# A change to a kernel

A Trainium2 kernel in raw Bass. Each change is traced through the code before it is run; then its result is given, and at the end why.

## The inputs

The reference program's inputs, by name, type and shape:

~~~text
x: float32 [64, 32, 256]
ctx_1024: float32 [64, 257, 128]
mask_BxS2_bf1: bool [64, 257]
L0_xattn_Wq: float32 [256, 2048]
L0_xattn_Wk: float32 [128, 1024]
L0_xattn_Wv: float32 [128, 1024]
L0_xattn_Wo: float32 [2048, 256]
L0_attn_Wqkv_w: float32 [768, 256]
L0_attn_Wqkv_b: float32 [768]
L0_attn_out_w: float32 [256, 256]
L0_attn_out_b: float32 [256]
L0_ffn_router_w: float32 [64, 256]
L0_ffn_w_gate: float32 [64, 256, 96]
L0_ffn_w_up: float32 [64, 256, 96]
L0_ffn_w_down: float32 [64, 96, 256]
L1_xattn_Wq: float32 [256, 2048]
L1_xattn_Wk: float32 [128, 2048]
L1_xattn_Wv: float32 [128, 2048]
L1_xattn_Wo: float32 [2048, 256]
L1_xattn_gq: float32 [128]
L1_xattn_gk: float32 [128]
L1_attn_wq_codes: float32 [256, 2048]
L1_attn_wq_scales: float32 [8, 2048]
L1_attn_bq: float32 [2048]
L1_attn_wk_codes: float32 [256, 2048]
L1_attn_wk_scales: float32 [8, 2048]
L1_attn_bk: float32 [2048]
L1_attn_wv_codes: float32 [256, 2048]
L1_attn_wv_scales: float32 [8, 2048]
L1_attn_bv: float32 [2048]
L1_attn_wo_codes: float32 [2048, 256]
L1_attn_wo_scales: float32 [64, 256]
L1_attn_bo: float32 [256]
L1_ffn_gate_w: float32 [256, 8]
L1_ffn_fc1_w: float32 [8, 256, 256]
L1_ffn_fc1_b: float32 [8, 256]
L1_ffn_fc2_w: float32 [8, 256, 256]
L1_ffn_fc2_b: float32 [8, 256]
L1_ffn_alpha: float32 [8]
~~~

## The kernel

This version passes the check below. Parts that the changes do not touch are left out, as marked.

~~~python
from contextlib import ExitStack
import concourse.bass as bass
from concourse import mybir
ALU = mybir.AluOpType
ACT = mybir.ActivationFunctionType
F32 = mybir.dt.float32
U32 = mybir.dt.uint32
AX_X = mybir.AxisListType.X
P = 128
B, T, D = 64, 32, 256
S2, DC = 257, 128
H, HD = 16, 128
KVH = 8
AH, AD = 16, 16
E0, K0, F0, CAP = 64, 8, 96, 64
# ... lines 16 to 19 left out
NT = B * T // P
BT = P // T
KEYS = B * S2
LN_EPS = 1e-5
SCALE = float(HD) ** -0.5
SLOTS = E0 * CAP
# ... lines 26 to 29 left out
PAIR = S2 + (S2 - 1) // P * DC
NOWHERE = SLOTS
DENSE = 2
RT = NT - DENSE
# ... lines 34 to 41 left out
    def __init__(self, eng, sem, base=0, passed=None):
        self.eng, self.sem, self.base, self.passed, self.n = eng, sem, base, passed, 0
# ... lines 44 to 49 left out
def apart(eng, passed):
    eng.sem_inc(passed, 1)
# ... lines 52 to 75 left out
class Scope:
    def __init__(self, nc, ctx, name):
        self.nc, self.ctx, self.name, self.began = nc, ctx, name, False
    def sb(self, name, shape, dt=F32):
        return self.ctx.enter_context(self.nc.sbuf_tensor(f"{self.name}_{name}", shape, dt))
    def ps(self, name, shape=(P, 512), dt=F32):
        return self.ctx.enter_context(self.nc.psum_tensor(f"{self.name}_{name}_ps", list(shape), dt))
    def sem(self, name):
        if not self.began:
            SIDES.next_stage()
            self.began = True
        return self.ctx.enter_context(self.nc.semaphore(f"{self.name}_{name}", num=SIDES.take()))
    def pool_dma_sem(self, name):
        return self.nc.alloc_semaphore(name=f"{self.name}_{name}", num=SIDES.take_kept())
    def block(self):
# ... lines 91 to 125 stand in the diff
                for c in range(NC):
                    pe.transpose(ps[:, c * P:(c + 1) * P], wq[:, c, h * HD:(h + 1) * HD], ident[:, :])
                pe.transpose(ps[:, 2 * P:3 * P], wk[:, kv], ident[:, :])
                pe.transpose(ps[:, 3 * P:4 * P], wv[:, kv], ident[:, :]).then_inc(turned, 1)
# ... lines 130 to 144 left out
        def _(dve):
            dve.memset(x_sb[:, NT:, :], 0.0).then_inc(padded, 1)
            dve.wait_ge(padded, 1)
            for h in range(H):
                dve.wait_ge(turned, h + 1)
                if h > 1:
                    dve.wait_ge(multiplied, h - 1)
# ... lines 152 to 157 stand in the diff
                act.wait_ge(multiplied, h + 1)
                act.activation(folded[:, h, :], prod_ps[h % 2][:, 0:FOLDED], ACT.Copy).then_inc(kept, 1)
        @block.gpsimd
        def _(pool):
            pool.memset(ident[:, :], 0.0).then_inc(zeroed, 1)
# ... lines 163 to 168 stand in the diff
class KeyNorms:
    NQ = H * HD // 512
    HQ = H // NQ
    PAIR = 2
    def __init__(self, sc, ident, ctxT, wk, stats, sums, rk_dram, chunks, banks=NQ, spans=(), groups=()):
        self.ident, self.ctxT, self.wk, self.stats, self.sums, self.rk_dram = ident, ctxT, wk, stats, sums, rk_dram
        self.order = {c: n for n, c in enumerate(chunks)}
# ... lines 176 to 227 left out
    def keep(self, act, j):
# ... lines 229 to 233 left out
        act.activation(self.rkT[:, j % 2, 0:n], self.rk_ps[0:H, 0:n], ACT.Copy).then_inc(self.rk_kept, 1)
    def stat(self, dve, c, q):
        n, m = self.rows(c), self.order[c] * self.NQ + q
        dve.wait_ge(self.keyed, m + 1)
        for p in range(self.HQ // self.PAIR):
            heads = slice(p * self.PAIR * HD, (p + 1) * self.PAIR * HD)
# ... lines 240 to 242 left out
    def begin_dve(self, dve):
        dve.memset(self.eps[:, :], LN_EPS).then_inc(self.eps_set, 1)
# ... lines 245 to 286 left out
def cross_attention(nc, I, layer, x_sb, ident, ctxT, folded, spare, rk_dram, last_cols, pairs, slots_all=None,
                    weights_all=None, slot_out=None, after=None, head=None, slot_rows=None, held=None):
    with ExitStack() as ctx:
        sc = Scope(nc, ctx, f"xa{layer}")
        G = 2
        NB = G * BT
        R = H * T // P
# ... lines 294 to 297 left out
        HP = H // 2
        RING, SCALES = (8, 4) if layer else (4, 2)
        ROWS = 8
        CTX_AHEAD = 4
        EARLY, EXP_AHEAD = 2, 4
        SR, AHEAD, ROWS_AT_ONCE = (10, 6, 2) if layer else (8, 4, 1)
        KB = S2 // P
        LAG = 3
        LOADS = 16 if layer else 32
# ... lines 307 to 316 stand in the diff
        if layer == 0:
            keys = sc.sb("keys", [P, RING, KB, DC])
        else:
            pair = sc.sb("pair", [P, RING, PAIR])
            columns, keys = pair[:, :, 0:S2], pair[:, :, S2:PAIR].rearrange("p n (k d) -> p n k d", k=KB)
        probs = sc.sb("probs", [P, SR, S2])
        top = sc.sb("top", [P, SR])
        total, share = sc.sb("total", [P, SR]), sc.sb("share", [P, SR])
        probsT = sc.sb("probsT", [P, 2, KB, H * T])
        mixT = sc.sb("mixT", [P, H, N])
        last_ctx = last_cols if layer else sc.sb("last_ctx", [P, B])
        if layer == 0:
            mask = sc.sb("mask", [P, B, S2], mybir.dt.uint8)
            mask_rows, any_row = sc.sb("mask_rows", [B, S2], mybir.dt.uint8), sc.sb("any_row", [B, 1])
            any_diag, ones, any_key = sc.sb("any_diag", [B, B]), sc.sb("ones", [B, P]), sc.sb("any_key", [P, B])
# ... lines 332 to 338 stand in the diff
            row_scale = sc.sb("row_scale", [P, NB, R])
            key_scale = key_scales(ctxT)
            shift = sc.sb("shift", [P, SR])
            places = sc.sb("places", [P, G, K0], U32)
            got = next_rows(ctxT)
# ... lines 344 to 346 left out
        misc_ps = [sc.ps(f"misc{n}") for n in range(2)]
# ... lines 348 to 361 left out
        dve_chain, pool_chain = sc.sem("dve_chain"), sc.sem("pool_chain")
        var_ready, rstd_ready, normed = sc.sem("var_ready"), sc.sem("rstd_ready"), sc.sem("normed")
        x_turned, xnT_ready = sc.sem("x_turned"), sc.sem("xnT_ready")
        q_made, q_kept_act, q_kept_dve = sc.sem("q_made"), sc.sem("q_kept_act"), sc.sem("q_kept_dve")
        plain_made, plain_kept, plain_squared, q_kept = (sc.sem(n) for n in ("plain_made", "plain_kept", "plain_squared", "q_kept"))
        summed, sums_flipped, rows_ready = sc.sem("summed"), sc.sem("sums_flipped"), sc.sem("rows_ready")
# ... lines 368 to 376 left out
        def _(sp):
            sc.clear_next(sp)
            if layer == 0:
                sp.dma_start(mask_rows[:, :], I["mask_BxS2_bf1"]).then_inc(rows_loaded, 16)
                sp.dma_start(last_rows[:, :], ctx_in[:, KB * P, :]).then_inc(last_loaded, 16)
                sp.dma_start(mask[:, 0:NB, :], I["mask_BxS2_bf1"][0:NB, :].partition_broadcast(P)).then_inc(pre_loaded, 16)
                for b in range(ROWS):
# ... lines 384 to 389 stand in the diff
                    to = pairs[bass.ds(item, 1), :, :].rearrange("a p n -> p (a n)")
                    sp.dma_start(to[:, 0:S2], ctxT[:, bass.ds(item * S2, S2)]).then_inc(columns_stored, 16)
                    sp.wait_ge(keys_ready, item + 1)
                    sp.dma_start(to[:, S2:PAIR], keys[:, b % RING, :, :].rearrange("p k d -> p (k d)")).then_inc(keys_stored[b % RING], 16)
                CLEARS = 2
                zeros = x_sb[:, NT:, :].rearrange("p a d -> p (a d)")
                parts = slot_rows.rearrange("(n p r) d -> n p (r d)", p=P, r=2)
                assert SLOTS == ITERS * CLEARS * 2 * P
                def clear(n):
                    sp.dma_start(parts[bass.ds(n, 1), :, :].rearrange("a p d -> p (a d)"), zeros).then_inc(cleared, 16)
# ... lines 400 to 414 left out
                sp.dma_start(slot_out[SLOTS:SLOTS + 1, :], x_sb[0:1, NT, :]).then_inc(cleared, 16)
                w_rows, out_rows = held_weights(held)
                sp.dma_start(w_rows, I["L0_attn_Wqkv_w"].rearrange("(c p) d -> p c d", p=P)).then_inc(next_loaded, 16)
                sp.dma_start(out_rows, I["L0_attn_out_w"].rearrange("(c p) d -> p c d", p=P)).then_inc(next_loaded, 16)
                sp.wait_ge(columns_stored, 16 * B)
                sp.wait_ge(cleared, 16 * (ITERS * CLEARS + 1))
                sp.wait_ge(next_loaded, 32)
# ... lines 422 to 442 left out
            sp.wait_ge(plain_made, ITERS * HP)
# ... lines 444 to 452 left out
        def _(pe):
            def turn_x(g):
                pe.wait_ge(normed, g * G + G)
                if not isinstance(g, int) or g > 0:
                    pe.wait_ge(added, (g - 1) * G)
                for t in range(G):
                    for c in range(NC):
                        ins = pe.transpose(misc_ps[0][:, c * N + t * P:c * N + (t + 1) * P],
                                           xn[:, t, c * P:(c + 1) * P], ident[:, :])
# ... lines 462 to 468 stand in the diff
                        ins = pe.matmul(misc_ps[hp % 2][:, j * N:(j + 1) * N], wq[:, c, h * HD:(h + 1) * HD], xnT[:, c, :],
                                        start=(c == 0), stop=(c == NC - 1))
                ins.then_inc(plain_made, 1)
            def turn_queries(g, hp):
                pe.wait_ge(plain_kept, g * HP + hp + 1)
                if hp >= 2:
                    pe.wait_ge(q_kept, g * HP + hp - 1)
                else:
                    pe.wait_ge(weighed, g * ST + PRE)
                for j in range(2):
                    ins = pe.matmul(score_ps[hp % 2][:, j * N:(j + 1) * N], folded[:, 2 * hp + j, 0:P], plain[:, hp % 2, j, :],
                                    start=True, stop=True)
                ins.then_inc(q_made, 1)
            def sum_squares(g, r):
                pe.wait_ge(plain_squared, g * HP + 2 * r + 2)
                if r < 2:
                    pe.wait_ge(turned_kept, g * ST)
                for j in range(HR):
                    pe.matmul(probsT_ps[r % 2][j * T:(j + 1) * T, r // 2 * N:(r // 2 + 1) * N], ones[:, :], squares[:, r % 2 * H // 2 + 2 * j:r % 2 * H // 2 + 2 * j + 2, :],
                              start=True, stop=True).then_inc(summed, 1)
            def all_queries(g, behind):
                plain_queries(g, 0)
                for hp in range(HP):
                    if hp + 1 < HP:
# ... lines 493 to 497 left out
            def turn_ctx(i, b):
                at, half = b % ROWS, b % 2
                pe.wait_ge(keys_loaded[at], (i * (NB // ROWS) + b // ROWS) * 32 + 32)
# ... lines 501 to 505 left out
            def queries(g, hp):
                if hp == 1 and not isinstance(g, int):
                    pe.wait_ge(ctx_kept, g * NB + CTX_AHEAD)
                if hp >= 2:
                    pe.wait_ge(q_kept_dve if hp % 2 else q_kept_act, g * (HP // 2) + hp // 2)
# ... lines 511 to 514 left out
                ins.then_inc(q_made, 1)
            def score(i, s):
# ... lines 517 to 523 left out
                pe.matmul(score_ps[s % 2][:, 0:S2], qT[:, b, r * HR:(r + 1) * HR, :].rearrange("p h t -> p (h t)"),
                          columns[:, b % RING, :] if layer else ctxT[:, bass.ds((i * NB + b) * S2, S2)], start=True, stop=True).then_inc(scored, 1)
# ... lines 526 to 531 left out
            def mix(i, m):
                b, half, k = m // (2 * KB), m // KB % 2, m % KB
                if k == 0:
                    pe.wait_ge(turned_kept, i * ST + (b * R + (half + 1) * (R // 2)))
# ... lines 536 to 539 left out
                cols = slice(half * (H * T // 2), (half + 1) * (H * T // 2))
# ... lines 541 to 544 left out
            def project(i, t, heads):
                if heads.start == 0:
                    pe.wait_ge(mix_kept, i * NB + (t + 1) * BT)
# ... lines 548 to 552 left out
            def queries_kept(g):
                if layer == 1:
                    pe.wait_ge(q_kept, g * HP + HP)
                    return
                pe.wait_ge(q_kept_act, g * (HP // 2) + HP // 2)
                pe.wait_ge(q_kept_dve, g * (HP // 2) + HP // 2)
            def iteration(i, last):
                if layer == 1:
                    pe.wait_ge(sums_flipped, i * R + R)
# ... lines 562 to 584 left out
                else:
# ... lines 586 to 588 left out
                    pe.wait_ge(q_kept_act, (i + 1) * (HP // 2) + HP // 2)
# ... lines 590 to 598 left out
            pe.sem_inc(mixed, RING)
# ... lines 600 to 615 left out
            if layer == 0:
                pe.wait_ge(any_ready, 2)
                pe.wait_ge(ones_set, 1)
                pe.matmul(misc_ps[1][:, 0:B], ones[:, :], any_diag[:, :], start=True, stop=True).then_inc(any_spread, 1)
# ... lines 620 to 627 left out
        @block.scalar
        def _(act):
            def keep_xnT(g):
# ... lines 631 to 652 stand in the diff
            def keep_queries(g, hp):
                act.wait_ge(q_made, g * HP + hp + 1)
                act.activation(qT[:, :, 2 * hp:2 * hp + 2, :].rearrange("p b h t -> p h b t"),
                               misc_ps[0][:, :].rearrange("p (h b t) -> p h b t", h=2, t=T), ACT.Copy
                               ).then_inc(q_kept_act, 1)
            def exp(i, s):
                b, col = s // R, slice(s % SR, s % SR + 1)
# ... lines 660 to 662 left out
                else:
                    act.wait_ge(shifted, i * (ST // ROWS_AT_ONCE) + s // ROWS_AT_ONCE + 1)
# ... lines 665 to 720 left out
            with act.Fori(0, ITERS - 1) as i:
                iteration(i, False)
            iteration(ITERS - 1, True)
        @block.vector
# ... lines 725 to 731 stand in the diff
                link(ins, alone=True)
                for t in range(G):
                    ins = dve.bn_aggr(mv[:, t, :], stats[:, t, :])
                ins.then_inc(var_ready, 1)
            def normalize(g):
                dve.wait_ge(rstd_ready, g + 1)
                dve.wait_ge(x_turned, g)
# ... lines 739 to 750 stand in the diff
                    dve.wait_ge(rows_ready, g * R + r - 1)
                dve.transpose(flips[:, r % 2, :, :], probsT_ps[r % 2][:, r // 2 * N:(r // 2 + 1) * N].rearrange("p (b t) -> p b t", t=T)
# ... lines 753 to 766 stand in the diff
                    dve.tensor_copy(qT[:, :, 2 * hp:2 * hp + 2, :].rearrange("p b h t -> p h b t"),
                                    misc_ps[1][:, :].rearrange("p (h b t) -> p h b t", h=2, t=T)).then_inc(q_kept_dve, 1)
            def weigh(i, s):
                b, r = s // R, s % R
                col = slice(s % SR, s % SR + 1)
# ... lines 772 to 781 left out
                dve.wait_ge(turned, i * ST + max(s - SR + 1, 0))
# ... lines 783 to 786 left out
            def shift_rows(i, first):
                b, r, cols = first // R, first % R, slice(first % SR, first % SR + ROWS_AT_ONCE)
                dve.wait_ge(weighed, i * ST + (first + ROWS_AT_ONCE + PRE))
# ... lines 790 to 798 left out
            def share_out(i, first, link):
                dve.wait_ge(exped, i * ST + (first + ROWS_AT_ONCE))
                cols = slice(first % SR, first % SR + ROWS_AT_ONCE)
# ... lines 802 to 805 left out
            def add(i, t):
                dve.wait_ge(projected, i * G + t + 1)
                tile = x_sb[:, bass.ds(i * G + t, 1), :].rearrange("p a d -> p (a d)")
                dve.tensor_tensor(tile, tile, misc_ps[t][:, 0:D], ALU.add).then_inc(added, 1)
            def take(j, n):
                t, k = n % G, n // G
                tile = x_sb[:, bass.ds((j + 1) * G + t, 1), :].rearrange("p a d -> p (a d)")
                if n == 0:
                    dve.wait_ge(gathered, j * (16 * G * K0) + 16 * K0)
                if k:
                    dve.wait_ge(taken[t], j * K0 + k)
                dve.scalar_tensor_tensor(out=tile, in0=got[:, t, k, :], scalar=weights_all[:, bass.ds(((j + 1) * G + t) * K0 + k, 1)],
                                         in1=tile, op0=ALU.mult, op1=ALU.add).then_inc(taken[t], 1)
            def all_taken(j):
                for t in range(G):
                    dve.wait_ge(taken[t], j * K0 + K0)
# ... lines 822 to 827 left out
            def iteration(i, last, more):
                link = Chain(dve, dve_chain, i * LINKS + FIRST, passed)
                for s in range(ST):
                    if s % ROWS_AT_ONCE == 0:
                        if EXP_AHEAD <= s + EARLY < ST:
                            share_out(i, s + EARLY, link)
                        if s + AHEAD < ST:
                            weigh_rows(i, s + AHEAD)
                    if layer == 0 and s % R == 3 and not (last and s // R + CTX_AHEAD >= NB):
                        keep_ctx(i, s // R + CTX_AHEAD)
                    if not last:
# ... lines 839 to 844 stand in the diff
                if not last:
                    keep_queries(i + 1, more)
                    for s in range(0, AHEAD, ROWS_AT_ONCE):
                        weigh_rows(i + 1, s)
                    for s in range(0, EXP_AHEAD, ROWS_AT_ONCE):
                        share_out(i + 1, s, link)
                    assert link.n == LINKS, link.n
                for t in range(G):
                    add(i, t)
# ... lines 854 to 867 stand in the diff
                dve.wait_ge(any_ready, 1)
                dve.tensor_scalar(any_diag[:, :], ident[0:B, 0:B], any_row[:, 0:1], None, ALU.mult).then_inc(any_ready, 1)
            keep_queries(0, layer == 1)
            if layer == 0:
                dve.wait_ge(last_turned, 1)
                dve.tensor_copy(last_cols[:, :], score_ps[0][:, 0:B])
# ... lines 874 to 879 left out
                dve.tensor_copy(any_key[:, :], misc_ps[1][:, 0:B]).then_inc(any_ready, 1)
# ... lines 881 to 894 left out
        def _(pool):
            LINKS = 1 + NB if layer == 0 else 1 + R
            FIRST = 1 if layer == 0 else 1 + R
            def norm_scale(g, link):
                pool.wait_ge(var_ready, g + 1)
                apart(pool, pool_passed)
                link(pool.tensor_scalar(rstd[:, :], mv[:, :, 1], LN_EPS, None, ALU.add))
                pool.tensor_tensor(rstd[:, :], rstd[:, :], minus_half[:, 0:G], ALU.pow).then_inc(rstd_ready, 1)
# ... lines 903 to 917 left out
            def row_scales(g, link):
                for r in range(R):
                    pool.wait_ge(sums_flipped, g * R + r + 1)
                    apart(pool, pool_passed)
                    link(pool.tensor_scalar(row_scale[:, :, r], flips[:, r % 2, :, 0], LN_EPS * HD, None, ALU.add))
                    pool.tensor_tensor(row_scale[:, :, r], row_scale[:, :, r], minus_half[:, 0:NB], ALU.pow).then_inc(rows_ready, 1)
                pool.wait_ge(rows_ready, (g + 1) * R)
                apart(pool, pool_passed)
            def iteration(i, last, more):
# ... lines 927 to 942 left out
                if layer == 1 and not last:
                    if more:
                        pool.wait_ge(gathered, i * (16 * G * K0) + 16 * K0 * (1 + G))
                    row_scales(i + 1, link)
                assert last or link.n == LINKS, link.n
            def next_places(g):
                if not isinstance(g, int) or g > 1:
                    for t in range(G):
                        pool.wait_ge(taken[t], (g - 1) * K0)
# ... lines 952 to 955 left out
            def gather(rows):
                for n in rows:
                    t, k = n // K0, n % K0
                    pool.indirect_dma_start(out=got[:, t, k, :], out_offset=None, in_=slot_out,
                                            in_offset=bass.IndirectOffsetOnAxis(ap=places[:, t, k:k + 1], axis=0),
                                            bounds_check=SLOTS, oob_is_err=False).then_inc(gathered, 16)
# ... lines 962 to 973 stand in the diff
                gather(range(K0, G * K0))
                pool.wait_ge(gathered, 16 * K0)
            if layer == 0:
                for n in range(RING):
                    pool.sem_inc(keys_stored[n], 16)
# ... lines 979 to 988 left out
            if layer == 1:
                pool.wait_ge(gathered, (ITERS - 2) * (16 * G * K0) + 16 * K0)
def next_rows(ctxT):
    return ctxT[:, 2 * SA_WEIGHT:2 * SA_WEIGHT + 2 * K0 * D].rearrange("p (g k d) -> p g k d", g=2, k=K0)
def key_scales(ctxT):
    R = H * T // P
    return ctxT[:, 3 * SA_WEIGHT:3 * SA_WEIGHT + 4 * R * S2].rearrange("p (n r s) -> p n r s", n=4, r=R)
def row_stats(dve, x_tile, stats, mv, link):
    link(dve.bn_stats(stats[:, :], x_tile), alone=True)
    return dve.bn_aggr(mv[:, :], stats[:, :])
# ... lines 999 to 1003 left out
def self_attention(nc, I, x_sb, ident, folded, wk_next, router):
    with ExitStack() as ctx:
        sc = Scope(nc, ctx, "sa0")
# ... lines 1007 to 1011 left out
        stats, mv, rstd, minus_half = sc.sb("stats", [P, 6]), sc.sb("mv", [P, 2]), sc.sb("rstd", [P, 1]), sc.sb("minus_half", [P, 1])
        xn, xnT = sc.sb("xn", [P, D]), sc.sb("xnT", [P, 2, NC, P])
# ... lines 1014 to 1022 left out
        loaded, mask_step = sc.sem("loaded"), sc.sem("mask_step")
        w_turned, w_kept, half_set = sc.sem("w_turned"), sc.sem("w_kept"), sc.sem("half_set")
        passed, dve_chain, pool_chain = sc.sem("passed"), sc.sem("dve_chain"), sc.sem("pool_chain")
        var_ready, rstd_ready, normed = sc.sem("var_ready"), sc.sem("rstd_ready"), sc.sem("normed")
# ... lines 1027 to 1047 left out
        def _(sp):
            sc.clear_next(sp)
            with nc.allow_non_contiguous_dma(reason="one bias per partition"):
                sp.dma_start(bias_qkv[:, :], I["L0_attn_Wqkv_b"].rearrange("(c p) -> p c", p=P)).then_inc(loaded, 16)
            sp.dma_start(bias_out[:, :], I["L0_attn_out_b"].partition_broadcast(P)).then_inc(loaded, 16)
# ... lines 1053 to 1055 left out
            sp.wait_ge(loaded, 32)
            sp.wait_ge(ahead_loaded, 32)
        @block.tensor
        def _(pe):
            def turn_x(n):
                pe.wait_ge(normed, n + 1)
# ... lines 1062 to 1088 left out
            def mix(n, odd):
# ... lines 1090 to 1093 left out
                for h in range(AH):
                    cols = slice(h * AD, (h + 1) * AD)
# ... lines 1096 to 1199 left out
        def _(dve):
# ... lines 1201 to 1204 left out
            def normalize(n):
                dve.wait_ge(rstd_ready, n + 1)
                dve.wait_ge(x_turned, n)
                dve.tensor_scalar(xn[:, :], tile_of(n), mv[:, 0:1], rstd[:, 0:1], ALU.subtract, ALU.mult).then_inc(normed, 1)
# ... lines 1209 to 1302 left out
def route(nc, I, x_sb, ident, router, slots_all, weights_all, slot_rows, norms_of, w_in, w_out, next_loads):
    with ExitStack() as ctx:
        sc = Scope(nc, ctx, "rt")
        RING = 4
        routerT = sc.sb("routerT", [P, NC, E0])
        upto, ones, slot_base = sc.sb("upto", [P, P]), sc.sb("ones", [P, P]), sc.sb("slot_base", [P, E0])
        stats, mv, rstd, minus_half = sc.sb("stats", [P, 2, 6]), sc.sb("mv", [P, 2, 2]), sc.sb("rstd", [P, 2]), sc.sb("minus_half", [P, 1])
        xn, xnT = sc.sb("xn", [P, RING, D]), sc.sb("xnT", [P, NC, P])
        prob, rest, chosen, before = (sc.sb(n, [P, E0]) for n in ("prob", "rest", "chosen", "before"))
# ... lines 1312 to 1320 left out
        passed, dve_chain, pool_chain = sc.sem("passed"), sc.sem("dve_chain"), sc.sem("pool_chain")
        var_ready, rstd_ready, normed = sc.sem("var_ready"), sc.sem("rstd_ready"), sc.sem("normed")
# ... lines 1323 to 1401 left out
        def _(dve):
# ... lines 1403 to 1408 left out
            def normalize(n):
                dve.wait_ge(rstd_ready, n + 1)
                if n >= RING:
                    dve.wait_ge(scattered[n % RING], n // RING * (16 * K0))
                dve.tensor_scalar(xn[:, n % RING, :], x_sb[:, n, :], mv[:, n % 2, 0:1], rstd[:, n % 2:n % 2 + 1],
                                  ALU.subtract, ALU.mult).then_inc(normed, 1)
# ... lines 1415 to 1479 left out
        def _(pool):
# ... lines 1481 to 1489 left out
            def scale_of(n):
# ... lines 1491 to 1494 left out
                at = slice(n % 2, n % 2 + 1)
# ... lines 1496 to 1515 left out
ROUTE_CHUNKS = 70
# ... lines 1517 to 1521 left out
ALL_CHUNKS = -(-KEYS // P)
def expert_loads(eng, I, w_in, w_out):
    def loads(t, loaded):
        both, u = slice(2 * t, 2 * t + 2), t % EXPERT_RING
# ... lines 1526 to 1531 left out
def experts(nc, I, ident, slot_rows, slot_out, norms_of, w_in, w_out, part_in):
    with ExitStack() as ctx:
        sc = Scope(nc, ctx, "ex")
        BUF = EXPERT_RING
        TURNS = E0 // 2
        PAIR = 2
# ... lines 1538 to 1550 left out
        rows_loaded, loaded = [sc.sem(f"rows_loaded{n}") for n in range(BUF)], [sc.sem(f"loaded{n}") for n in range(BUF)]
# ... lines 1552 to 1715 left out
def first_rows(sc, xn=None):
    G = 2
    return dict(stats=sc.sb("stats", [P, G, 6]), mv=sc.sb("mv", [P, G, 2]), rstd=sc.sb("rstd", [P, G]),
                xn=sc.sb("xn", [P, G, D]) if xn is None else xn)
def bridge(nc, I, x_sb, ident, ctxT, slots_all, weights_all, slot_out, wk, wv, wo, gains, norms_of, folded, wq, head):
    with ExitStack() as ctx:
        sc = Scope(nc, ctx, "br")
        G = 2
# ... lines 1724 to 1735 left out
        half_set, measured, var_ready, eased, rstd_ready, normed = (sc.sem(n) for n in (
            "half_set", "measured", "var_ready", "eased", "rstd_ready", "normed"))
        half = sc.sb("half", [P, G])
# ... lines 1739 to 1753 left out
        def _(pe):
            def turn_head(h):
                at, ps = slice(h * HD, (h + 1) * HD), turned_ps[h % 2]
# ... lines 1757 to 1835 left out
                dve.tensor_scalar(head["xn"][:, t, :], x_sb[:, t, :], head["mv"][:, t, 0:1], head["rstd"][:, t:t + 1],
                                  ALU.subtract, ALU.mult).then_inc(normed, 1)
# ... lines 1838 to 1850 left out
            pool.tensor_scalar(head["rstd"][:, :], head["mv"][:, :, 1], LN_EPS, None, ALU.add).then_inc(eased, 1)
            pool.wait_ge(eased, 1)
            pool.tensor_tensor(head["rstd"][:, :], head["rstd"][:, :], half[:, :], ALU.pow).then_inc(rstd_ready, 1)
# ... lines 1854 to 1856 left out
        sc = Scope(nc, ctx, "moe")
        wq = spare[:, :].rearrange("p (c n) -> p c n", c=NC)
        stats, sums = sc.sb("kn_stats", [P, ROUTE_CHUNKS, 2, 2, 6]), sc.sb("kn_sums", [P, ALL_CHUNKS, H])
# ... lines 1860 to 1881 left out
class fp4_weights:
    def __init__(self, I, big, spare):
        self.I = I
        self.wq, self.wk, self.wo, self.wv = (big[:, n * SA_WEIGHT:(n + 1) * SA_WEIGHT] for n in range(4))
# ... lines 1886 to 1894 left out
        chunks, cols = self.place(name, g)
# ... lines 1896 to 1899 left out
    def load_codes(self, sp, name, g, loaded):
        chunks, cols = self.place(name, g)
        sp.dma_start(self.piece(name, g), self.I[f"L1_attn_{name}_codes"].rearrange("(c p) n -> p c n", p=P)[:, chunks, cols]
                     ).then_inc(loaded, 16)
    def load_scales(self, sp, m, loaded):
        PARTS = P // FP4_ROWS
        name, g = self.pieces[m]
        chunks, cols = self.place(name, g)
# ... lines 1908 to 1911 left out
def self_attention_fp4(nc, I, x_sb, ident, weights, ahead, w, q, expert_rows, expert_ids):
    with ExitStack() as ctx:
        sc = Scope(nc, ctx, "sa1")
        G = 4
        NG = H // G
        wq, wk, wv, wo = (weights.whole(n) for n in ("wq", "wk", "wv", "wo"))
        bias_q, bias_k, bias_v = (sc.sb(n, [P, H]) for n in ("bias_q", "bias_k", "bias_v"))
        bias_out = sc.sb("bias_out", [P, D])
        stats, mv, rstd, minus_half = sc.sb("stats", [P, 6]), sc.sb("mv", [P, 2]), sc.sb("rstd", [P, 1]), sc.sb("minus_half", [P, 1])
        xn, xnT = sc.sb("xn", [P, D]), sc.sb("xnT", [P, NC, P])
# ... lines 1922 to 1929 left out
        loaded, zeroed, half_set, ahead_loaded = sc.sem("loaded"), sc.sem("zeroed"), sc.sem("half_set"), sc.sem("ahead_loaded")
        passed, dve_chain, pool_chain = sc.sem("passed"), sc.sem("dve_chain"), sc.sem("pool_chain")
        var_ready, rstd_ready, normed = sc.sem("var_ready"), sc.sem("rstd_ready"), sc.sem("normed")
        x_turned, xnT_ready = sc.sem("x_turned"), sc.sem("xnT_ready")
        q_made, q_kept, k_made, k_kept, v_made, v_kept = (sc.sem(n) for n in (
# ... lines 1935 to 1941 left out
        prob, others, chosen, before, gate, code, picked = (sc.sb("r_" + n, [P, E1]) for n in (
            "prob", "others", "chosen", "before", "gate", "code", "picked"))
# ... lines 1944 to 1947 left out
        held, started = sc.sb("held", [P, E1, RT]), sc.sb("started", [P, 4, 2 * E1])
# ... lines 1949 to 2150 left out
        def _(dve):
# ... lines 2152 to 2156 left out
            def normalize(n):
                dve.wait_ge(rstd_ready, n + 1)
                dve.wait_ge(x_turned, n)
                dve.tensor_scalar(xn[:, :], tile_of(n), mv[:, 0:1], rstd[:, 0:1], ALU.subtract, ALU.mult).then_inc(normed, 1)
# ... lines 2161 to 2369 left out
def last_experts(nc, I, x_sb, ident, out, w, q, expert_rows, expert_ids, expert_out):
    with ExitStack() as ctx:
        sc = Scope(nc, ctx, "ff1")
        FC = F1 // P
        KEPT = 3
        GT = DENSE
# ... lines 2376 to 2381 left out
        stats, mv, rstd = sc.sb("stats", [P, GT, 6]), sc.sb("mv", [P, GT, 2]), sc.sb("rstd", [P, GT])
        xn, xnT = sc.sb("xn", [P, GT, D]), sc.sb("xnT", [P, NC, GT, P])
# ... lines 2384 to 2397 left out
        half_set, pair_set, passed, dve_chain, pool_chain = (sc.sem(n) for n in ("half_set", "pair_set", "passed", "dve_chain", "pool_chain"))
        var_ready, rstd_ready, normed, x_turned, xnT_ready, routed, shifted, exped = (sc.sem(n) for n in (
# ... lines 2400 to 2600 left out
        def _(dve):
# ... lines 2602 to 2617 left out
            def normalize(t):
                dve.wait_ge(rstd_ready, 1)
                dve.tensor_scalar(xn[:, t, :], x_sb[:, RT + t, :], mv[:, t, 0:1], rstd[:, t:t + 1], ALU.subtract, ALU.mult
                                  ).then_inc(normed, 1)
            def shift():
# ... lines 2623 to 2625 left out
                dve.tensor_tensor(prob[:, :, :], logits, per_tile(top[:, :]), ALU.subtract).then_inc(shifted, 1)
# ... lines 2627 to 2692 left out
        def _(pool):
            link = Chain(pool, pool_chain, 0, passed)
            pool.memset(minus_half[:, :], -0.5).then_inc(half_set, 1)
            pool.wait_ge(half_set, 1)
            pool.wait_ge(var_ready, GT)
            apart(pool, passed)
            link(pool.tensor_scalar(rstd[:, :], mv[:, :, 1], LN_EPS, None, ALU.add))
            pool.tensor_tensor(rstd[:, :], rstd[:, :], minus_half[:, :], ALU.pow).then_inc(rstd_ready, 1)
# ... lines 2701 to 2709 left out
def build(nc, I, out):
# ... lines 2711 to 2715 left out
    with ExitStack() as ctx:
        sc = Scope(nc, ctx, "all")
        x_sb, ident = sc.sb("x", [P, NT + 2, D]), sc.sb("ident", [P, P])
        big, spare = sc.sb("big", [P, KEYS]), sc.sb("spare", [P, NC * H * HD])
        last_cols = sc.sb("last_cols", [P, B])
        sa1 = fp4_weights(I, big, spare)
        with ExitStack() as cross:
            sc = Scope(nc, cross, "cross")
            rk_dram = nc.dram_tensor("rk", (B, RK_COPIES, H, S2), F32).ap()
            slot_rows = nc.dram_tensor("slot_rows", (SLOTS, D), F32).ap()
# ... lines 2726 to 2739 stand in the diff
            cross_attention(nc, I, 1, x_sb, ident, ctxT, folded, spare, rk_dram, last_cols, pairs, slots_all, weights_all, slot_out,
                            sa1, head=head)
        last = Scope(nc, ctx, "ff1")
        w, loads = expert_weights(nc, last, I)
        q = expert_queue(last)
        expert_rows = pairs.rearrange("b p n -> (b p n)")[0:EXPERT_ROWS * D].rearrange("(r d) -> r d", d=D)
# ... lines 2746 to 2777 left out
~~~

## The check

Each version is built for the chip and then run in the instruction-level simulator with its race detector on. The run must end, and the outputs must be finite and agree with the reference within bounds. A version can fail by a data race, a semaphore race, a deadlock, NaN or inf, wrong values, a read of memory that it has not written, or a refusal by the build. The simulator fills memory that was never written with NaN and refuses most reads of bytes that still belong to an earlier tile.

## Change 1, to the kernel above

~~~diff
--- before.py
+++ after.py
@@ -91,35 +91,43 @@
         return self.ctx.enter_context(self.nc.Block())
     def clear_next(self, sp):
         sp.sem_clear(SIDES.other())
-def begin(nc, I, x_sb, ident, folded):
+FIRST_TILES = 2
+def tiles_of(x):
+    return x.rearrange("(n b) t d -> (b t) n d", b=BT)
+def begin(nc, I, x_sb, ident, folded, head):
     with ExitStack() as ctx:
         sc = Scope(nc, ctx, "in")
-        QUARTERS = 4
-        HQ, KVQ = H // QUARTERS, KVH // QUARTERS
+        PARTS = [(0, 2), (2, 6), (6, 10), (10, 14), (14, H)]
         wq, wo = sc.sb("wq", [P, NC, H * HD]), sc.sb("wo", [P, H, D])
         wk, wv = sc.sb("wk", [P, KVH * HD]), sc.sb("wv", [P, KVH * HD])
         wT = sc.sb("wT", [P, 2, 4 * P])
         turned_ps, prod_ps = [sc.ps(f"turned{n}") for n in range(2)], [sc.ps(f"prod{n}") for n in range(2)]
         x_loaded, padded, zeroed, made = sc.sem("x_loaded"), sc.sem("padded"), sc.sem("zeroed"), sc.sem("made")
-        loaded = [sc.sem(f"loaded{q}") for q in range(QUARTERS)]
+        loaded = [sc.sem(f"loaded{q}") for q in range(len(PARTS))]
         turned, wT_ready, multiplied, kept = sc.sem("turned"), sc.sem("wT_ready"), sc.sem("multiplied"), sc.sem("kept")
+        half_set, measured, var_ready, eased, rstd_ready, normed = (sc.sem(n) for n in (
+            "half_set", "measured", "var_ready", "eased", "rstd_ready", "normed"))
+        half = sc.sb("half", [P, FIRST_TILES])
+        MEASURE, NORMALIZE = 8, 12
         block = sc.block()
         @block.sync
         def _(sp):
             sc.clear_next(sp)
-            for q in range(QUARTERS):
-                cols, kv_cols, heads = (slice(q * n, (q + 1) * n) for n in (HQ * HD, KVQ * HD, HQ))
+            for q, (a, b) in enumerate(PARTS):
+                cols, kv_cols, heads = slice(a * HD, b * HD), slice(a // 2 * HD, b // 2 * HD), slice(a, b)
                 sp.dma_start(wq[:, :, cols], I["L0_xattn_Wq"].rearrange("(c p) n -> p c n", p=P)[:, :, cols]).then_inc(loaded[q], 16)
                 sp.dma_start(wk[:, kv_cols], I["L0_xattn_Wk"][:, kv_cols]).then_inc(loaded[q], 16)
                 sp.dma_start(wv[:, kv_cols], I["L0_xattn_Wv"][:, kv_cols]).then_inc(loaded[q], 16)
                 sp.dma_start(wo[:, heads, :], I["L0_xattn_Wo"].rearrange("(h d) n -> d h n", d=HD)[:, heads, :]).then_inc(loaded[q], 16)
-            sp.dma_start(x_sb[:, 0:NT, :], I["x"].rearrange("(n b) t d -> (b t) n d", b=BT)).then_inc(x_loaded, 16)
+                if q == 1:
+                    sp.dma_start(x_sb[:, 0:FIRST_TILES, :], tiles_of(I["x"])[:, 0:FIRST_TILES, :]).then_inc(x_loaded, 16)
             sp.wait_ge(x_loaded, 16)
         @block.tensor
         def _(pe):
             def turn(h):
-                if h % HQ == 0:
-                    pe.wait_ge(loaded[h // HQ], 64)
+                for q, (a, b) in enumerate(PARTS):
+                    if h == a:
+                        pe.wait_ge(loaded[q], 64)
                 if h > 1:
                     pe.wait_ge(wT_ready, h - 1)
                 ps, kv = turned_ps[h % 2], slice(h // 2 * HD, (h // 2 + 1) * HD)
@@ -152,6 +160,20 @@
                 w, ps = wT[:, h % 2], turned_ps[h % 2]
                 dve.tensor_scalar(w[:, 0:2 * P], ps[:, 0:2 * P], -SCALE, None, ALU.mult)
                 dve.tensor_copy(w[:, 2 * P:4 * P], ps[:, 2 * P:4 * P]).then_inc(wT_ready, 1)
+                if h == MEASURE:
+                    dve.wait_ge(x_loaded, 16)
+                    for t in range(FIRST_TILES):
+                        dve.bn_stats(head["stats"][:, t, :], x_sb[:, t, :]).then_inc(measured, 1)
+                if h == MEASURE + 1:
+                    for t in range(FIRST_TILES):
+                        dve.wait_ge(measured, t + 1)
+                        dve.bn_aggr(head["mv"][:, t, :], head["stats"][:, t, :]).then_inc(var_ready, 1)
+                if h == NORMALIZE:
+                    dve.wait_ge(rstd_ready, 1)
+                    for t in range(FIRST_TILES):
+                        dve.wait_ge(var_ready, t + 1)
+                        dve.tensor_scalar(head["xn"][:, t, :], x_sb[:, t, :], head["mv"][:, t, 0:1], head["rstd"][:, t:t + 1],
+                                          ALU.subtract, ALU.mult).then_inc(normed, 1)
         @block.scalar
         def _(act):
             for h in range(H):
@@ -163,6 +185,12 @@
             pool.wait_ge(zeroed, 1)
             pool.affine_select(out=ident[:, :], in_=ident[:, :], compare_op=ALU.not_equal, fill=1.0, base=0,
                                pattern=[[-1, P]], channel_multiplier=1).then_inc(made, 1)
+            pool.memset(half[:, :], -0.5).then_inc(half_set, 1)
+            pool.wait_ge(half_set, 1)
+            pool.wait_ge(var_ready, FIRST_TILES)
+            pool.tensor_scalar(head["rstd"][:, :], head["mv"][:, :, 1], LN_EPS, None, ALU.add).then_inc(eased, 1)
+            pool.wait_ge(eased, 1)
+            pool.tensor_tensor(head["rstd"][:, :], head["rstd"][:, :], half[:, :], ALU.pow).then_inc(rstd_ready, 1)
 SA_WEIGHT = NC * H * HD
 SA_GROUPS = 4
 SCALE_SLOTS = 4
@@ -307,10 +335,9 @@
         PORTION = G * K0 // NB
         ROW_STATS = ST // 2
         PRE = (SCALES - 1) * R
-        assert S2 == KB * P + 1 and 2 * KB == R and R <= AHEAD <= 2 * R and SR % ROWS_AT_ONCE == 0
+        assert FIRST_TILES == G and S2 == KB * P + 1 and 2 * KB == R and R <= AHEAD <= 2 * R and SR % ROWS_AT_ONCE == 0
         NQ = H * HD // 512
         wq = spare[:, :].rearrange("p (c n) -> p c n", c=NC) if layer else None
-        head = head or first_rows(sc)
         stats, mv, rstd, xn = (head[n] for n in ("stats", "mv", "rstd", "xn"))
         minus_half, xnT = sc.sb("minus_half", [P, G * H]), sc.sb("xnT", [P, NC, N])
         qT = sc.sb("qT", [P, NB, H, T]) if layer else spare[:, :].rearrange("p (b h t) -> p b h t", b=NB, h=H)
@@ -332,7 +359,7 @@
             valid, bias = sc.sb("valid", [P, S2]), sc.sb("bias", [P, 2, S2])
             last_key = sc.sb("last_key", [P, ROWS, DC])
             rows, last_rows = held[:, :].rearrange("p (n k d) -> p n k d", n=ROWS, k=KB), sc.sb("last_rows", [B, DC])
-            cleared, next_loaded = sc.sem("cleared"), sc.sem("next_loaded")
+            cleared, next_loaded, x_loaded = sc.sem("cleared"), sc.sem("next_loaded"), sc.sem("x_loaded")
         else:
             plain, squares = sc.sb("plain", [P, 2, 2, N]), folded[:, :, P:2 * P]
             flips, ones = sc.sb("flips", [P, 2, NB, T]), sc.sb("ones", [P, T])
@@ -384,6 +411,7 @@
                     sp.dma_start(rows[:, b], ctx_in[b:b + 1, 0:KB * P, :].rearrange("a (k p) d -> p (a k) d", p=P)
                                  ).then_inc(keys_loaded[b], 16)
                     sp.dma_start(last_key[:, b, :], ctx_in[b:b + 1, KB * P, :].broadcast_to([P, DC])).then_inc(keys_loaded[b], 16)
+                sp.dma_start(x_sb[:, FIRST_TILES:NT, :], tiles_of(I["x"])[:, FIRST_TILES:NT, :]).then_inc(x_loaded, 16)
                 sp.dma_start(mask[:, NB:B, :], I["mask_BxS2_bf1"][NB:B, :].partition_broadcast(P)).then_inc(rest_loaded, 16)
                 def store(item, b):
                     sp.wait_ge(ctx_kept, item + 1)
@@ -462,7 +490,7 @@
                 ins.then_inc(x_turned, 1)
             def plain_queries(g, hp):
                 if hp >= 2:
-                    pe.wait_ge(plain_kept, g * HP + hp - 1)
+                    pe.wait_ge(plain_squared, g * HP + hp - 1)
                 for j in range(2):
                     h = 2 * hp + j
                     for c in range(NC):
@@ -631,22 +659,29 @@
                 act.wait_ge(x_turned, g + 1)
                 act.activation(xnT[:, :, :], misc_ps[0][:, :].rearrange("p (c n) -> p c n", c=NC), ACT.Copy
                                ).then_inc(xnT_ready, 1)
+            def keep_plain(g, hp):
+                act.wait_ge(plain_made, g * HP + hp + 1)
+                if not isinstance(g, int) or hp >= 2:
+                    act.wait_ge(q_made, g * HP + hp - 1)
+                act.activation(plain[:, hp % 2, :, :], misc_ps[hp % 2][:, :].rearrange("p (j n) -> p j n", j=2), ACT.Copy
+                               ).then_inc(plain_kept, 1)
             def square(g, hp):
                 r = hp // 2
-                act.wait_ge(plain_kept, g * HP + hp + 1)
                 if not isinstance(g, int) or r >= 2:
                     act.wait_ge(summed, HR * (g * R + r - 1))
                 at = r % 2 * H // 2 + hp % 2 * 4
-                act.activation(squares[:, at:at + 4, :], plain[:, hp % 2, :, :].rearrange("p j (a n) -> p (j a) n", n=P),
+                act.activation(squares[:, at:at + 4, :], misc_ps[hp % 2][:, :].rearrange("p (a n) -> p a n", n=P),
                                ACT.Square).then_inc(plain_squared, 1)
             def keep_turned_queries(g, hp):
                 act.wait_ge(q_made, g * HP + hp + 1)
                 act.activation(qT[:, :, 2 * hp:2 * hp + 2, :].rearrange("p b h t -> p h b t"),
                                score_ps[hp % 2][:, :].rearrange("p (h b t) -> p h b t", h=2, t=T), ACT.Copy).then_inc(q_kept, 1)
             def all_queries(g, behind):
+                keep_plain(g, 0)
                 square(g, 0)
                 for hp in range(HP):
                     if hp + 1 < HP:
+                        keep_plain(g, hp + 1)
                         square(g, hp + 1)
                     keep_turned_queries(g, hp)
                     behind(hp)
@@ -725,7 +760,7 @@
         def _(dve):
             FIRST = 1 + EXP_AHEAD // ROWS_AT_ONCE
             LINKS = 1 + ST // ROWS_AT_ONCE
-            TAKES = G * K0 // (HP // 2)
+            TAKES = G * K0 // (R - 1)
             def row_stats(g, link):
                 for t in range(G):
                     ins = dve.bn_stats(stats[:, t, :], x_sb[:, bass.ds(g * G + t, 1), :])
@@ -739,12 +774,6 @@
                 for t in range(G):
                     dve.tensor_scalar(xn[:, t, :], x_sb[:, bass.ds(g * G + t, 1), :], mv[:, t, 0:1], rstd[:, t:t + 1],
                                       ALU.subtract, ALU.mult).then_inc(normed, 1)
-            def keep_plain(g, hp):
-                dve.wait_ge(plain_made, g * HP + hp + 1)
-                if not isinstance(g, int) or hp >= 2:
-                    dve.wait_ge(q_made, g * HP + hp - 1)
-                    dve.wait_ge(plain_squared, g * HP + hp - 1)
-                dve.tensor_copy(plain[:, hp % 2, :, :], misc_ps[hp % 2][:, :].rearrange("p (j n) -> p j n", j=2)).then_inc(plain_kept, 1)
             def flip_sums(g, r):
                 dve.wait_ge(summed, HR * (g * R + r + 1))
                 if not isinstance(g, int) or r >= 2:
@@ -753,14 +782,11 @@
                               ).then_inc(sums_flipped, 1)
             def keep_queries(g, more=False):
                 if layer == 1:
-                    for hp in range(HP):
-                        keep_plain(g, hp)
-                        if hp % 2 and hp > 1:
-                            flip_sums(g, hp // 2 - 1)
-                        if more:
-                            for n in range(hp * TAKES // 2, (hp + 1) * TAKES // 2):
+                    for r in range(R):
+                        flip_sums(g, r)
+                        if more and r < R - 1:
+                            for n in range(r * TAKES, (r + 1) * TAKES if r < R - 2 else G * K0):
                                 take(g, n)
-                    flip_sums(g, R - 1)
                     return
                 for hp in range(1, HP, 2):
                     dve.wait_ge(q_made, g * HP + hp + 1)
@@ -839,6 +865,8 @@
                         if s == ROW_STATS:
                             if layer == 1:
                                 all_taken(i)
+                            else:
+                                dve.wait_ge(x_loaded, 16)
                             row_stats(i + 1, link)
                         if s == ROW_STATS + R:
                             normalize(i + 1)
@@ -854,14 +882,10 @@
             dve.sem_inc(weighed, PRE)
             every_last = ctxT[:, S2 - 1:KEYS:S2] if layer == 0 else None
             link = Chain(dve, dve_chain, 0, passed)
-            if layer == 0:
-                row_stats(0, link)
-                normalize(0)
-            else:
-                dve.sem_inc(var_ready, 1)
-                dve.sem_inc(normed, G)
-                dve.sem_inc(dve_chain, 1)
-                link.n = 1
+            dve.sem_inc(var_ready, 1)
+            dve.sem_inc(normed, G)
+            dve.sem_inc(dve_chain, 1)
+            link.n = 1
             if layer == 0:
                 dve.wait_ge(rows_loaded, 16)
                 dve.tensor_reduce(any_row[:, :], mask_rows[:, :], AX_X, ALU.max).then_inc(any_ready, 1)
@@ -962,12 +986,9 @@
             pool.memset(minus_half[:, :], -0.5).then_inc(begun, 1)
             pool.wait_ge(begun, 1)
             link = Chain(pool, pool_chain, 0, pool_passed)
-            if layer == 0:
-                norm_scale(0, link)
-            else:
-                pool.sem_inc(rstd_ready, 1)
-                pool.sem_inc(pool_chain, 1)
-                link.n = 1
+            pool.sem_inc(rstd_ready, 1)
+            pool.sem_inc(pool_chain, 1)
+            link.n = 1
             if layer == 1:
                 pool.memset(ones[:, :], 1.0).then_inc(ones_set, 1)
                 next_places(1)
@@ -2726,14 +2747,16 @@
             slot_out = nc.dram_tensor("slot_out", (SLOTS + 1, D), F32).ap()
             pairs = nc.dram_tensor("pairs", (B, P, PAIR), F32).ap()
             ctxT, folded = big, sc.sb("folded", [P, H, FOLDED])
-            begin(nc, I, x_sb, ident, folded)
             head = first_rows(Scope(nc, cross, "first"), x_sb[:, NT:, :])
             slots_all, weights_all = sc.sb("slots", [P, NT + 2, K0], U32), sc.sb("weights", [P, NT * K0])
             with ExitStack() as moe:
                 sc = Scope(nc, moe, "moe_w")
                 wk = sc.sb("wk1", [P, H * HD])
-                cross_attention(nc, I, 0, x_sb, ident, ctxT, folded, spare, None, last_cols, pairs, slot_out=slot_out,
-                                slot_rows=slot_rows, held=wk)
+                with ExitStack() as early:
+                    early_head = first_rows(Scope(nc, early, "early"))
+                    begin(nc, I, x_sb, ident, folded, early_head)
+                    cross_attention(nc, I, 0, x_sb, ident, ctxT, folded, spare, None, last_cols, pairs, slot_out=slot_out,
+                                    head=early_head, slot_rows=slot_rows, held=wk)
                 router = sc.sb("router", [E0, D])
                 self_attention(nc, I, x_sb, ident, folded, wk, router)
                 routed_experts(nc, I, x_sb, ident, ctxT, rk_dram, folded, spare, wk, router, slot_rows, slot_out, slots_all, weights_all, head)
~~~

### Trace

1. Hunks in diff order.
- `begin`: five `PARTS`, five `loaded` semaphores, x tiles 0..1 loaded under q == 1, new PE load test.
- `begin` DVE: `bn_stats`, `bn_aggr`, normalise at h = 8, 9, 12 into `head`.
- `begin` Pool: `half`, `rstd`, semaphores `half_set`, `eased`, `rstd_ready`.
- `cross_attention`: assert on `FIRST_TILES`, `head` required, layer 0 `x_loaded`, DMA of tiles 2..15, DVE wait before `row_stats`.
- PE `plain_queries` waits on `plain_squared` instead of `plain_kept`.
- `keep_plain` moves from DVE to ACT; `square` reads `misc_ps`.
- DVE `keep_queries` for layer 1 keeps only flips and takes; `TAKES` changes.
- Layer 0 prologues use bare `sem_inc`.
- `build`: `early` scope, later `begin`.

2. Do the parts cover each head's operands? Query ranges are 0-2, 2-6, 6-10, 10-14, 14-16; KV ranges are 0-1, 1-3, 3-5, 5-7, 7-8. Head 2 uses KV 1 (part 1), head 15 uses KV 7 (part 4). Each part makes four DMAs, 64 on its own semaphore, and `turn` waits for 64 at h == a. Covered.

3. Head chain in `begin`. At h = 8 DVE waits `x_loaded` 16, then writes stats with `measured` 1, 2. At h = 9 it waits for 1 and 2 before each `bn_aggr`, giving `var_ready` 1, 2. Pool waits for 2, adds epsilon, waits `eased`, applies pow, and increments `rstd_ready`. DVE waits for that and for `var_ready` at h = 12. Each same-engine read after write has a semaphore; the Trainium skill's VectorE page says that the drain is no visibility fence. Pool does not depend on anything after h = 9, so no cycle.

4. Space in `begin`, which now runs with more tiles alive. Taking NC = 2 and FOLDED = 384, long-lived bytes per partition are 18432 + 512 + 65792 + 16384 + 256 + 24576 = 125952. Head, slots, weights, `wk1` and `early` add about 11.5 KB; `begin` itself adds about 45 KB. The total is near 182 KB, below roughly 208 KiB.

5. Late x load. DMA writes tiles 2..15 in layer 0. Iteration 0 adds only to tiles 0 and 1. The first reader of tile 2 is `row_stats(1)`, and `dve.wait_ge(x_loaded, 16)` stands just before it. `normalize(1)` and later adds follow on DVE. `zeros` reads tiles from NT upward, which the DMA does not touch.

6. Layer 0 counts. Removed `row_stats(0)` gave `var_ready` 1 and one link; `normalize(0)` gave `normed` 2; `norm_scale(0)` gave `rstd_ready` 1 and one link. The increments restore 1, 2, 1 and link 1 on both engines. FIRST on DVE is 1 + 4 = 5, met by one link plus four `share_out`. `xn` comes from `early_head`, written in `begin` under the same handle.

7. `misc_ps` in layer 1. Both readers of what `plain_queries` writes there are now on ACT: `keep_plain(hp)`, then `square(hp)`. `plain_queries(hp)` waits for `plain_squared` g*8 + hp - 1, so hp = 2 needs square(0), and ACT is FIFO, so keep(0) is over too. For the last pair, `sum_squares(g, 3)` waits for g*8 + 8 on PE. The square view of four blocks of 128 holds the same elements as the old `(j a)` view. `plain[:, hp % 2]` is protected by `q_made` g*8 + hp - 1; `square` no longer reads it.

8. Can PE and ACT lock? keep(2) needs q_made 1, from turn_queries(0), which needs plain_kept 1. plain_queries(6) needs square(4), which needs `summed` of r = 0. That sum needs only squares 0 and 1 and old `turned_kept`. Its place in PE's loop is in the omitted lines; on the printed waits no cycle shows.

9. Takes: R = 4, TAKES = 16 // 3 = 5, ranges 0-5, 5-10, 10-16. All sixteen occur once, in order, so `taken[t]` reaches K0 per iteration.

10. Waits lost with DVE's `keep_plain`: `plain_made`, `q_made`, `plain_squared`. Its increment `plain_kept` also carried DVE's progress to other engines. Which accesses relied on that? `sum_squares(g, r)` writes `probsT_ps[r % 2]`, columns `r // 2 * N` onward. With N = 256, r = 0 and r = 2 share bank `probsT_ps[0]`: columns 0..255 and 256..511. r = 1 and r = 3 share the other. `flip_sums` reads the same tiles on DVE.

11. Order before the change, g = 0. DVE ran keep(0..3), flip(0), keep(4), keep(5), flip(1), keep(6), keep(7), flip(2). `sum_squares(2)` waits `plain_squared` 6, thus square(5), which waited `plain_kept` 6, thus DVE's keep(5), after flip(0). `sum_squares(3)` waits for 8, thus keep(7), after flip(1). Each bank was read out before PE wrote it again.

12. Order after it. `sum_squares(2)` waits for `plain_squared` 6. square(5) follows keep(5) on ACT, which waits `plain_made` 6 and `q_made` 4. square(5) has r = 2 and waits for `summed` HR*1, which says PE finished sum 0, not that DVE read it. `turned_kept` is waited only for r < 2, and `q_kept` comes from ACT. No printed wait in this chain names `sums_flipped`; PE's `pe.wait_ge(sums_flipped, i * R + R)` comes at iteration start, too late. So flip(0) reading bank `probsT_ps[0]` and PE writing columns 256..511 of it are unordered.

13. Do disjoint columns excuse it? The matmuls j = 0..3 write partitions 0..127, all quadrants, and the flip reads all 128. The Trainium skill's PSUM page says two engines in one bank × quadrant collide even at disjoint columns. The same pair exists for sum 3 against flip(1), made wider by takes 0..4, which DVE now runs between flip(0) and flip(1). The rows_ready waits do not order PE behind the flips of this group. The inner lines of PE's `all_queries` are left out, so an unseen wait there cannot be excluded.

14. Weighing. The riskiest access of the early work, `row_stats(1)` on late-loaded tiles, is closed by its `x_loaded` wait. What remains is the lost order between `flip_sums(r)` on DVE and `sum_squares(r + 2)` on PE in one PSUM bank, reached in layer 1's first query group. No value error or hang is met earlier on the printed lines. A PSUM bank conflict is the forecast; the doubt lies in the omitted PE lines.

Verdict before the run: it fails with a data race (chance of passing: 27 in 100).

### Result

The version failed with a data race.

~~~text
PsumBankConflict: PSUM bank conflict (core 0): PE WRITE(xa1_probsT0_ps) and the earlier DVE READ(xa1_probsT0_ps) both use PSUM bank 4, partitions 0-31, and nothing orders them: the earlier instruction is DVE instruction #2568 and engine PE is only synchronized with DVE instructions through #2567.
Prior Instruction I-13902 : DVE StreamTranspose wait:S[xa1_summed]>=4 out=[dt.float32@xa1_flips_set:[[512, 128], [1, 256]]] in=[dt.float32@xa1_probsT0_ps_set:[[512, 128], [1, 256]]]  update:S[xa1_sums_flipped]++1
Current Instruction I-12372 :  PE Matmult wait:S[xa1_plain_squared]>=6 out=[dt.float32@xa1_probsT0_ps_set+256:[[512, 32], [1, 256]]] in=[dt.float32@cross_folded_set+128:[[8192, 128], [512, 2], [1, 128]], dt.float32@xa1_ones_set:[[32, 128], [1, 32]]] start_tensor_calc=True stop_tensor_calc=True tile_size=(128, 32) tile_position=(0, 0)  update:S[xa1_summed]++1
~~~

## Trying a fix

Steps 12 and 13 found this: DVE #2568, the StreamTranspose of `flip_sums` reading `xa1_probsT0_ps`, against PE's Matmult at +256 waiting `xa1_plain_squared` >= 6, so r = 2. PE knows DVE only through #2567. `sum_squares` must itself wait for flip r - 2, for r = 3 as well.

~~~diff
--- before.py
+++ after.py
@@ -512,4 +512,6 @@
                 if r < 2:
                     pe.wait_ge(turned_kept, g * ST)
+                else:
+                    pe.wait_ge(sums_flipped, g * R + r - 1)
                 for j in range(HR):
                     pe.matmul(probsT_ps[r % 2][j * T:(j + 1) * T, r // 2 * N:(r // 2 + 1) * N], ones[:, :], squares[:, r % 2 * H // 2 + 2 * j:r % 2 * H // 2 + 2 * j + 2, :],
~~~

For r = 2 and 3 the counts are g * R + 1 and g * R + 2, exactly flips 0 and 1, so each bank is read out before its second half is written. `flip_sums(g, 0)` and `flip_sums(g, 1)` need only sums 0 and 1 and takes that do not depend on these queries, so no cycle shows. The old order had the same dependencies. What remains is another order lost with DVE's `keep_plain` in left-out lines. Chance of passing: 84 in 100.

The patched version passed the check.

The run confirms that waiting for flip r - 2 suffices under the check; it was not run on a chip. The patch cures the fault, for r = 3 too, and adds no order the old kernel lacked; r = 3 was not tested alone. The try's "need only sums 0 and 1 and takes" is false: in loop groups both flips also wait for `rows_ready`. Their counts, g * R - 1 and g * R, are reached by the group before, so those waits make no cycle with this group's sums. The place of `sum_squares` in PE's `all_queries` is in left-out lines, so that no deadlock follows rests on the run.

## Why change 1 failed

The deciding rule comes from the Trainium skill's PSUM page: two engines in one bank × quadrant conflict even at disjoint columns. Before the change, the square that PE waited for stood behind DVE's `keep_plain`, and that copy stood behind the flip on DVE's queue.

On a chip. That page reports a hardware error and wrong reads when such accesses overlap, so a run could end in that error or with wrong sums; not run.

The trace in hindsight. The forecast was right, and by the true cause: steps 10 to 12 found the order lost with `keep_plain`, and the message names that pair.

Step 4 is false. It says "FOLDED = 384"; the message shows `cross_folded_set` with a partition stride of 8192 elements and a head stride of 512, so FOLDED is 512. `folded` takes 32768 bytes, not 24576. Its "125952" should be 134144, and "near 182 KB" should be about 190680 bytes, still below roughly 208 KiB.

Step 13's doubt about an unseen wait in PE's `all_queries` is settled for r = 2: nothing there orders the flip. Step 8 rested partly on left-out lines; the patched version ran without a deadlock. The patched version shows no second fault behind the first.

To carry over. When a copy moves from one engine to another, list what its semaphore also proved about the old engine's earlier accesses. In PSUM, order each later access by another engine to the same bank and quadrant, even at other columns; where no other wait does so, a wait on the semaphore of the earlier access will.
